# A change to a kernel

A Trainium2 kernel in raw Bass. Each change is traced through the code before it is run; then its result is given, and at the end why.

## The inputs

From the reference program:

~~~python
kernel_name = 'mk_decoder_preln_d1_seqx_r2_f2cef7'
~~~

The reference program's inputs, by name, type and shape:

~~~text
x: float32 [8, 224, 512]
ctx_1024: float32 [8, 750, 512]
mask_1x1xSxS2_fk0: float32 [1, 1, 224, 750]
L0_attn_qkv_w: float32 [1536, 512]
L0_attn_proj_w: float32 [512, 512]
L0_attn_proj_b: float32 [512]
L0_attn_curvature: float32 [1, 4, 1, 1]
L0_xattn_Wq: float32 [512, 512]
L0_xattn_bq: float32 [512]
L0_xattn_Wk: float32 [512, 512]
L0_xattn_bk: float32 [512]
L0_xattn_Wv: float32 [512, 512]
L0_xattn_bv: float32 [512]
L0_xattn_Wo: float32 [512, 512]
L0_xattn_bo: float32 [512]
L0_ffn_w_q: float32 [512, 2048]
L0_ffn_bn_gamma: float32 [2048]
L0_ffn_bn_beta: float32 [2048]
L0_ffn_keys: float32 [8, 128, 2, 128]
L0_ffn_down_embed: float32 [16384, 512]
L0_ffn_up_embed: float32 [16384, 512]
~~~

## The kernel

This version passes the check below. Parts that the changes do not touch are left out, as marked.

~~~python
from contextlib import ExitStack
import concourse.bass as bass
from concourse import mybir
F32 = mybir.dt.float32
U32 = mybir.dt.uint32
ALU = mybir.AluOpType
ACT = mybir.ActivationFunctionType
AX_X = mybir.AxisListType.X
B, S, D = 8, 224, 512
SC = 750
H, HD = 16, 32
N_SDPA, N_HYP, N_COS = 6, 4, 6
N_DOT = N_SDPA + N_COS
HEADS = (*range(N_SDPA), *range(N_SDPA + N_HYP, H), *range(N_SDPA, N_SDPA + N_HYP))
P = 128
KC = D // P
TT = 112
NT = S // TT
CT, NC = 125, SC // 125
HC = SC // 2
HB = 3 * TT
NU = NT * H
HYW = TT + S
LN_EPS = 1e-5
NEG = -3.0e38
SQRT_HD = float(HD) ** 0.5
def spread(ap, axis, n):
    ap = ap.unsqueeze(axis)
    shape = list(ap.shape)
    shape[axis] = n
    return ap.to_broadcast(shape)
class Steps:
    def __init__(self, sem, per):
        self.sem, self.per = sem, per
    def at(self, b, n):
        return b * self.per + n
def self_units():
    return ([(t, h) for t in range(NT) for h in range(N_DOT)]
            + [(t, h) for t in range(NT) for h in range(N_DOT, H)])
UNITS = self_units()
N_SDOT = NT * N_DOT
# ... lines 42 to 44 left out
def build_attention(nc, a, x2_dram):
    with ExitStack() as ctx:
        def sb(name, shape, dt=F32):
            return ctx.enter_context(nc.sbuf_tensor(name, shape, dt))
        def psum(name, shape):
            return ctx.enter_context(nc.psum_tensor(name, shape, F32))
        def sem(name):
            return ctx.enter_context(nc.semaphore(name))
        def steps(name, per):
            return Steps(sem(name), per)
# ... lines 55 to 65 left out
        rot_cos = sb("rot_cos", [TT, NT, HD])
        rot_sin = sb("rot_sin", [TT, NT, HD])
        curv = sb("curv", [P, N_HYP])
# ... lines 69 to 73 left out
        neg_curv = sb("neg_curv", [P, N_HYP])
        inv_curv = sb("inv_curv", [P, N_HYP])
        root_inv_curv = sb("root_inv_curv", [P, N_HYP])
        norm_add = sb("norm_add", [TT, N_COS + N_HYP])
        factor = sb("factor", [TT, 2 * NT, H])
# ... lines 79 to 84 left out
        act_t = sb("act_t", [P, KC, S])
        stats = sb("stats", [TT, NT, 6])
        mean_var = sb("mean_var", [TT, NT, 2])
        var_eps = sb("var_eps", [TT, NT])
        rstd = sb("rstd", [TT, NT])
        qk = sb("qk", [TT, 2 * NT, D + P])
        sums = sb("sums", [TT, 2 * NT, N_COS + N_HYP])
# ... lines 92 to 98 stand in the diff
        prob = ring[:, 3:6, :]
        room = prob.rearrange("p i n -> p (i n)")
        rot_a = room[:, 0:2 * D].rearrange("p (i n) -> p i n", i=2)
        rot_b = room[:, 2 * D:4 * D].rearrange("p (i n) -> p i n", i=2)
        squares = neg_s[:, 0:2, 0:(N_COS + N_HYP) * HD]
        arg = neg_s[:, :, S:S + N_HYP * TT]
        hyp = qk[:, 0:3, 0:N_HYP * TT]
# ... lines 106 to 111 left out
        inv_spread = keys_t[:].rearrange("p c s -> p (c s)")[:, 0:NT * KC * TT].rearrange("p (t n) -> p t n", t=NT)
        ps_s = [psum(f"ps_s{i}", [P, 2, 512]) for i in range(2)]
        bank = [ps_s[0][:, 0, :], ps_s[0][:, 1, :], ps_s[1][:, 0, :], ps_s[1][:, 1, :]]
        ps_t = [psum(f"ps_t{i}", [P, 512]) for i in range(2)]
        ps_o = [psum(f"ps_o{i}", [P, 512]) for i in range(2)]
        def hyp_part(blocks, t, hh):
            return blocks[:, t:2 * t + 1, hh * TT:(hh + 1) * TT]
# ... lines 119 to 150 left out
        hyp_done = steps("hyp_done", N_HYP * NT)
        arg_ready = steps("arg_ready", N_HYP * NT)
# ... lines 153 to 158 left out
        s_done = steps("s_done", N_SDOT)
# ... lines 160 to 183 left out
        def head_rows_of(h):
            return slice(HD * (h % 4), HD * (h % 4 + 1))
# ... lines 186 to 194 left out
        def _(sp):
            def weight(dst, src, loaded):
                sp.dma_start(dst[:], src.rearrange("(c p) n -> p c n", p=P)).then_inc(loaded, 16)
# ... lines 198 to 210 left out
        def _(pe):
            def k_group(b, g, n):
                c, part = g // 2, g % 2
                for kc in range(KC):
                    mm = nc.tensor.matmul(bank[n % 4][:, 0:HC], w_k[:, kc, c * P:(c + 1) * P],
                                          ctx_t[:, kc, part * HC:(part + 1) * HC],
                                          start=(kc == 0), stop=(kc == KC - 1))
                mm.then_inc(k_done.sem, 1)
            def act_transpose(b, t):
                for c in range(KC):
                    mm = nc.tensor.transpose(ps_t[t][:, c * TT:(c + 1) * TT], x_n[:, t, c * P:(c + 1) * P],
                                             ident[0:TT, 0:TT])
                mm.then_inc(act_tr.sem, 1)
            def spread_sums(b, k):
                pe.wait_ge(inv_ready.sem, inv_ready.at(b, k + 1))
                for t in range(NT):
                    for c in range(KC):
                        mm = nc.tensor.matmul(ps_t[t][:, c * TT:(c + 1) * TT], head_rows[:, t * KC + c, :], inv_sum[:],
                                              start=True, stop=True)
                    mm.then_inc(inv_spread_done.sem, 1)
            def project(out, w, t, done):
                for kc in range(KC):
                    mm = nc.tensor.matmul(out[0:TT, :], act_t[:, kc, t * TT:(t + 1) * TT], w[:, kc, :],
                                          start=(kc == 0), stop=(kc == KC - 1))
                mm.then_inc(done.sem, 1)
            def v_step(b, m):
                j, kc = m // KC, m % KC
                if kc == 0:
                    if j < 2:
                        pe.wait_ge(arg_ready.sem, arg_ready.at(b, N_HYP * NT))
                    else:
                        pe.wait_ge(v_ready.sem, v_ready.at(b, j - 1))
                mm = nc.tensor.matmul(bank[2 + j % 2][0:CT, :], ctx_t[:, kc, j * CT:(j + 1) * CT], w_v[:, kc, :],
                                      start=(kc == 0), stop=(kc == KC - 1))
                if kc == KC - 1:
                    mm.then_inc(v_done.sem, 1)
            pe.wait_ge(w_k_in, 16)
            pe.wait_ge(pool_consts, 3)
            with pe.Fori(0, B) as b:
# ... lines 250 to 256 left out
                for j in range(3 * NT):
                    t, part = j // 3, j % 3
                    if part == 0:
# ... lines 260 to 264 left out
                    for kc in range(KC):
                        mm = nc.tensor.matmul(bank[j % 4][0:TT, :], act_t[:, kc, t * TT:(t + 1) * TT],
                                              w_qkv[:, kc, part * D:(part + 1) * D],
                                              start=(kc == 0), stop=(kc == KC - 1))
                    mm.then_inc(qkv_done.sem, 1)
                for g, last in zip(range(4, 7), ((vs_ready, 1), (rot_parts, 3), (rot_parts, 4))):
                    pe.wait_ge(last[0].sem, last[0].at(b, last[1]))
                    k_group(b, g, g + 2)
                for g in range(3 * NT):
# ... lines 274 to 284 left out
                    for c in range(KC if r < 2 else 2):
                        src = qk[:, 2 * t + r, c * P:(c + 1) * P] if r < 2 else qk[:, 2 * t + c, D:D + P]
                        mm = nc.tensor.transpose(ps_t[g % 2][:, c * TT:(c + 1) * TT], src, ident[0:TT, 0:TT])
                    mm.then_inc(qk_tr.sem, 1)
                pe.wait_ge(q_turned.sem, q_turned.at(b, 2 * NT))
                pe.wait_ge(k_turned.sem, k_turned.at(b, NT))
                pe.wait_ge(k_ready.sem, k_ready.at(b, 2 * KC))
                for g in range(N_HYP * NT):
                    t, hh = g // N_HYP, g % N_HYP
# ... lines 294 to 303 stand in the diff
                    nk = (t + 1) * TT
                    if u < 2:
# ... lines 306 to 314 stand in the diff
                    if u >= 2:
                        pe.wait_ge(pt_ready.sem, pt_ready.at(b, u - 1))
                    for j in range(t + 1):
                        mm = nc.tensor.transpose(ps_t[u % 2][0:TT, j * TT:(j + 1) * TT],
                                                 prob[:, u % 3, j * TT:(j + 1) * TT], ident[0:TT, 0:TT])
                    mm.then_inc(p_tr.sem, 1)
                def weigh(u):
                    t, h = UNITS[u]
                    pe.wait_ge(pt_ready.sem, pt_ready.at(b, u + 1))
                    for j in range(t + 1):
                        mm = nc.tensor.matmul(out_t(t, h), v_s[:, j, h * HD:(h + 1) * HD],
                                              prob_t[0:TT, u % 2, j * TT:(j + 1) * TT], start=(j == 0), stop=(j == t))
                    mm.then_inc(pv_done.sem, 1)
# ... lines 328 to 339 left out
                nc.tensor.transpose(ps_t[0][0:NU, 0:TT], row_sum[:], ident[0:TT, 0:TT]).then_inc(sum_tr.sem, 1)
# ... lines 341 to 343 left out
                for t in range(NT):
                    pe.wait_ge(act_ready.sem, act_ready.at(b, NT + t + 1))
                    project(ps_o[t], w_proj, t, proj_done)
# ... lines 347 to 353 left out
                for c in range(KC):
                    for kc in range(KC):
                        mm = nc.tensor.matmul(bank[c][:, 0:S], w_q[:, kc, c * P:(c + 1) * P], act_t[:, kc, :],
                                              start=(kc == 0), stop=(kc == KC - 1))
                    mm.then_inc(q2_done.sem, 1)
                def cross_scores(p):
                    if p >= 1:
                        pe.wait_ge(cs_masked.sem, cs_masked.at(b, 2 * p))
                    for part in range(2):
                        for u in (2 * p, 2 * p + 1):
                            t, h = u // H, u % H
                            rows = head_rows_of(h)
                            mm = nc.tensor.matmul(ps_s[u % 2][0:TT, part, 0:HC], q_t[rows, h // 4, t * TT:(t + 1) * TT],
                                                  k_t[rows, h // 4, part * HC:(part + 1) * HC], start=True, stop=True)
                            if part == 1:
                                mm.then_inc(cs_done.sem, 1)
                def cross_turn(u):
                    pe.wait_ge(cp_ready.sem, cp_ready.at(b, u + 1))
                    for i in range(2):
                        if u >= 1:
                            pe.wait_ge(cpt_ready.sem, cpt_ready.at(b, 2 * u - 1 + i))
                        for j in range(3):
                            o = (3 * i + j) * CT
                            mm = nc.tensor.transpose(ps_t[i][0:CT, j * TT:(j + 1) * TT], ring[:, u % 6, o:o + CT],
                                                     ident[0:TT, 0:TT])
                        mm.then_inc(cp_tr.sem, 1)
                def cross_weigh(p):
                    for j in range(NC):
                        if j % 3 == 0:
                            pe.wait_ge(cpt_ready.sem, cpt_ready.at(b, 4 * p + 2 + j // 3 + 1))
                        for u in (2 * p, 2 * p + 1):
                            t, h = u // H, u % H
                            mm = nc.tensor.matmul(out_t(t, h), v_c[:, j, h * HD:(h + 1) * HD],
                                                  prob_t[0:CT, u % 2, j * TT:(j + 1) * TT], start=(j == 0),
                                                  stop=(j == NC - 1))
                    mm.then_inc(cpv_done.sem, 1)
# ... lines 390 to 399 left out
                nc.tensor.transpose(ps_t[0][0:NU, 0:TT], row_sum[:], ident[0:TT, 0:TT]).then_inc(sum_tr.sem, 1)
# ... lines 401 to 405 left out
        def _(dve):
# ... lines 407 to 414 left out
            nc.vector.drain()
# ... lines 416 to 418 left out
            nc.vector.drain().then_inc(consts, 1)
            def norm(b, src, k):
                for t in range(NT):
                    nc.vector.bn_stats(stats[:, t, :], src[:, t, :])
                nc.vector.drain()
                for t in range(NT):
                    nc.vector.bn_aggr(mean_var[:, t, :], stats[:, t, :])
                nc.vector.drain()
# ... lines 427 to 429 left out
                for t in range(NT):
                    nc.vector.tensor_scalar(x_n[:, t, :], src[:, t, :], mean_var[:, t, 0:1], rstd[:, t:t + 1],
                                            ALU.subtract, ALU.mult).then_inc(xn_ready.sem, 1)
# ... lines 433 to 441 left out
            def inverses(b, k):
                dve.wait_ge(sum_tr.sem, sum_tr.at(b, k + 1))
                nc.vector.reciprocal(inv_sum[:], ps_t[0][0:NU, 0:TT]).then_inc(inv_ready.sem, 1)
            def outputs(b, k):
# ... lines 446 to 448 left out
                nc.vector.drain()
# ... lines 450 to 454 left out
            with dve.Fori(0, B) as b:
# ... lines 456 to 459 left out
                for r in range(2 * NT):
                    t, part = r // 2, r % 2
# ... lines 462 to 470 left out
                    for s in range(2):
                        last = nc.vector.tensor_tensor(parts[:, :, s, :], src[:, :, 1 - s, :],
                                                       spread(rot_sin[:, t, s * HD // 2:(s + 1) * HD // 2], 1, H),
                                                       ALU.mult)
                    last.then_inc(rot_parts.sem, 1)
                for r in range(2 * NT):
                    dve.wait_ge(sq_ready.sem, sq_ready.at(b, r + 1))
                    nc.vector.tensor_reduce(sums[:, r, :], squares[:, r % 2, :].rearrange("p (h d) -> p h d", d=HD),
                                            AX_X, ALU.add).then_inc(sq_used.sem, 1)
                nc.vector.drain()
# ... lines 481 to 487 left out
                nc.vector.drain()
                nc.vector.reciprocal(factor[:, :, N_SDPA:N_DOT], sums[:, :, 0:N_COS])
                nc.vector.drain()
                nc.vector.tensor_scalar(factor[:, 0:2 * NT:2, N_SDPA:N_DOT], factor[:, 0:2 * NT:2, N_SDPA:N_DOT],
                                        SQRT_HD, None, ALU.mult)
                nc.vector.drain()
# ... lines 494 to 502 left out
                for g in range(N_HYP * NT):
                    t, hh = g // N_HYP, g % N_HYP
                    nk = (t + 1) * TT
# ... lines 506 to 509 left out
                def shift(u):
                    t, h = UNITS[u]
                    nk, off = (t + 1) * TT, t * TT
                    if u < N_SDOT:
                        dve.wait_ge(s_done.sem, s_done.at(b, u + 1))
# ... lines 515 to 520 left out
                    nc.vector.tensor_tensor_reduce(by_tile(neg_s[:, u % 3, 0:nk]), src,
                                                   by_tile(causal[:, off:off + nk]), -1.0, 3.4e38,
                                                   ALU.add, ALU.min, neg_max[:, u:u + 1]).then_inc(s_shifted.sem, 1)
                def turned(u):
                    t, h = UNITS[u]
                    nk = (t + 1) * TT
# ... lines 527 to 531 left out
                for u in range(NU + 3):
# ... lines 533 to 536 left out
                    if RECIP_AT <= u < RECIP_AT + 6:
# ... lines 538 to 540 left out
                        part = hyp[:, i // 2, (i % 2) * 2 * TT:(i % 2 + 1) * 2 * TT]
                        nc.vector.reciprocal(part, part)
                        if i % 2 == 1:
                            nc.vector.drain()
# ... lines 545 to 557 left out
                for t in range(NT):
                    dve.wait_ge(proj_done.sem, proj_done.at(b, t + 1))
                    nc.vector.tensor_tensor(x1[:, t, :], ps_o[t][0:TT, :], x_b[:, t, :], ALU.add)\
                        .then_inc(x1_ready.sem, 1)
                nc.vector.drain()
# ... lines 563 to 567 left out
                for c in range(1, KC, 2):
                    dve.wait_ge(q2_done.sem, q2_done.at(b, c + 1))
                    nc.vector.tensor_scalar(q_t[:, c, :], bank[c][:, 0:S], bq[:, c:c + 1], None, ALU.add)\
                        .then_inc(q2_ready[1].sem, 1)
                def masked(u):
                    t = u // H
# ... lines 574 to 576 left out
                    nc.vector.scalar_tensor_tensor(ring[:, u % 6, :].rearrange("p (i n) -> p i n", i=2),
                                                   ps_s[u % 2][0:TT, :, 0:HC], 1.0 / SQRT_HD,
                                                   mask[:, t, :].rearrange("p (i n) -> p i n", i=2),
                                                   ALU.mult, ALU.mult).then_inc(cs_masked.sem, 1)
                def shifted(u):
                    t = u // H
                    dve.wait_ge(cs_masked.sem, cs_masked.at(b, u + 1))
                    dve.sem_inc(passed_dve, 1)
                    nc.vector.tensor_tensor_reduce(ring[:, u % 6, :], ring[:, u % 6, :], mask_bias[:, t, :], -1.0, 3.4e38,
                                                   ALU.add, ALU.min, neg_max[:, u:u + 1]).then_inc(cs_shifted.sem, 1)
# ... lines 587 to 593 left out
                for t in range(NT):
                    dve.wait_ge(proj_done.sem, proj_done.at(b, NT + t + 1))
                    nc.vector.tensor_tensor(x2[:, t, :], ps_o[t][0:TT, :], x_b[:, t, :], ALU.add)\
                        .then_inc(x2_ready.sem, 1)
        @block.scalar
        def _(act):
            for dst, src in ((mask, a["mask"].rearrange("(t p) s -> p t s", p=TT)),
# ... lines 601 to 605 left out
                act.dma_start(dst[:], src).then_inc(tables_in, 16)
# ... lines 607 to 609 left out
            def k_out(b, g, n):
                act.wait_ge(k_done.sem, k_done.at(b, g + 1))
                c, part = g // 2, g % 2
                nc.scalar.activation(k_t[:, c, part * HC:(part + 1) * HC], bank[n % 4][:, 0:HC], ACT.Identity,
                                     bias=bk[:, c:c + 1]).then_inc(k_ready.sem, 1)
            nc.scalar.drain().then_inc(consts, 1)
            with act.Fori(0, B) as b:
                for g in range(4):
                    k_out(b, g, g)
                for t in range(NT):
                    j = 3 * t + 2
                    act.wait_ge(qkv_done.sem, qkv_done.at(b, j + 1))
                    nc.scalar.copy(v_s[:, t, :], bank[j % 4][0:TT, :]).then_inc(vs_ready.sem, 1)
# ... lines 623 to 625 left out
                for g in range(5, 7):
                    k_out(b, g, g + 2)
                for g in range(3 * NT):
                    t, r = g // 3, g % 3
                    if r == 1:
                        continue
                    if g == 3:
# ... lines 633 to 642 stand in the diff
                    t, h = UNITS[u]
                    nk = (t + 1) * TT
                    if u == ROOT_AT:
                        act.wait_ge(hyp_sq_ready.sem, hyp_sq_ready.at(b, 1))
                        nc.scalar.activation(hyp, hyp, ACT.Sqrt).then_inc(hyp_root_ready.sem, 1)
                    if u == LN_AT:
                        act.wait_ge(hyp_sum_ready.sem, hyp_sum_ready.at(b, 1))
# ... lines 650 to 653 left out
                    nc.scalar.activation(prob[:, u % 3, 0:nk], neg_s[:, u % 3, 0:nk], ACT.Exp,
                                         bias=neg_max[:, u:u + 1], scale=-1.0,
                                         accum_out=row_sum[:, t * H + h:t * H + h + 1]).then_inc(p_ready.sem, 1)
                for c in range(0, KC, 2):
                    act.wait_ge(q2_done.sem, q2_done.at(b, c + 1))
                    nc.scalar.activation(q_t[:, c, :], bank[c][:, 0:S], ACT.Identity, bias=bq[:, c:c + 1])\
# ... lines 660 to 664 left out
                def cross_turned(u):
                    for i in range(2):
# ... lines 667 to 669 left out
                        nc.scalar.copy(prob_t[0:CT, u % 2, i * HB:(i + 1) * HB], ps_t[i][0:CT, 0:HB])\
                            .then_inc(cpt_ready.sem, 1)
                for u in range(NU):
                    cross_exp(u)
                    if u >= 1:
                        cross_turned(u - 1)
                cross_turned(NU - 1)
                act.wait_ge(x2_ready.sem, x2_ready.at(b, NT))
                act.dma_start(batch_of(x2_v, b), x2[:]).then_inc(x2_stored.sem, 16)
# ... lines 679 to 684 stand in the diff
            pool.wait_ge(pool_consts, 1)
            nc.gpsimd.affine_select(out=ident[:], in_=ident[:], compare_op=ALU.not_equal, fill=1.0, base=0,
                                    pattern=[[-1, P]], channel_multiplier=1).then_inc(pool_consts, 1)
            nc.gpsimd.affine_select(out=head_rows[:].rearrange("r k (g d) -> r k g d", d=HD),
                                    in_=head_rows[:].rearrange("r k (g d) -> r k g d", d=HD),
                                    compare_op=ALU.not_equal, fill=1.0, base=0,
                                    pattern=[[-4, NT * KC], [-1, 4], [0, HD]], channel_multiplier=1)
            nc.gpsimd.affine_select(out=causal[:, 0:TT], in_=causal[:, 0:TT], compare_op=ALU.is_ge, fill=NEG, base=0,
                                    pattern=[[-1, TT]], channel_multiplier=1)
            nc.gpsimd.affine_select(out=causal[:, TT:], in_=causal[:, TT:], compare_op=ALU.is_ge, fill=NEG, base=TT,
                                    pattern=[[-1, S]], channel_multiplier=1).then_inc(pool_consts, 1)
            pool.wait_ge(consts, 2)
            with pool.Fori(0, B) as b:
                def root(k):
                    pool.wait_ge(var_ready.sem, var_ready.at(b, k + 1))
                    nc.gpsimd.tensor_tensor(rstd[:], var_eps[:], minus_half[:], ALU.pow).then_inc(rstd_ready.sem, 1)
                root(0)
                nc.gpsimd.tensor_tensor(x_b[:], x_in[:], spread(proj_b[0:TT, :], 1, NT), ALU.add)\
                    .then_inc(xb_ready.sem, 1)
                for r in range(2 * NT):
                    pool.wait_ge(rot_parts.sem, rot_parts.at(b, r + 1))
                    nc.gpsimd.tensor_tensor(qk[:, r, 0:D], rot_a[:, r % 2, :], rot_b[:, r % 2, :], ALU.add)\
# ... lines 707 to 710 left out
                    heads = qk[:, r, N_SDPA * HD:D]
                    nc.gpsimd.tensor_tensor(squares[:, r % 2, :], heads, heads, ALU.mult).then_inc(sq_ready.sem, 1)
                pool.wait_ge(arg_ready.sem, arg_ready.at(b, N_HYP * NT))
                pool.sem_inc(passed_pool, 1)
                nc.gpsimd.tensor_scalar(hyp, arg, 1.0, None, ALU.add).then_inc(arg1_ready.sem, 1)
                pool.wait_ge(hyp_root_ready.sem, hyp_root_ready.at(b, 1))
                nc.gpsimd.tensor_tensor(hyp, hyp, arg, ALU.add).then_inc(hyp_sum_ready.sem, 1)
                pool.wait_ge(hyp_ln_ready.sem, hyp_ln_ready.at(b, 1))
                pool.sem_inc(passed_pool, 1)
                for hh in range(N_HYP):
                    part = hyp[:, :, hh * TT:(hh + 1) * TT]
                    last = nc.gpsimd.tensor_scalar(part, part, root_inv_curv[0:TT, hh:hh + 1], 1e-6, ALU.mult, ALU.add)
                last.then_inc(hyp_scaled.sem, 1)
                root(1)
                nc.gpsimd.tensor_tensor(x_b[:], x1[:], spread(bo[0:TT, :], 1, NT), ALU.add)\
                    .then_inc(x1b_ready.sem, 1)
HF = 8
KD = 128
NK = 128
TOP = 8
NF = 2 * HF
TOK = B * S
NTF = TOK // P
QC = 4
QN = TOK // QC
# ... lines 736 to 742 stand in the diff
BN_EPS = 1e-5
PICK = NTF * TOP
def build_norm(nc, x2_dram, acc, xn_all, xn_t, ident):
    with ExitStack() as ctx:
        def sb(name, shape, dt=F32):
            return ctx.enter_context(nc.sbuf_tensor("n_" + name, shape, dt))
        def sem(name):
            return ctx.enter_context(nc.semaphore("n_" + name))
# ... lines 751 to 756 left out
        ps_t = [ctx.enter_context(nc.psum_tensor(f"n_ps_t{i}", [P, 512], F32)) for i in range(2)]
# ... lines 758 to 768 left out
        def _(sp):
            for i in range(2):
                n = slice(0, 2) if i == 0 else slice(2, NTF)
# ... lines 772 to 775 left out
        def _(pool):
# ... lines 777 to 779 left out
            with pool.Fori(0, NTF // 2) as i:
# ... lines 781 to 787 left out
        def _(pe):
            pe.sem_inc(turned, 2)
            with pe.Fori(0, NTF // 2) as i:
                for s in range(2):
                    pe.wait_ge(normed, 2 * i + s + 1)
                    pe.wait_ge(turned_out, 2 * i + s + 1)
                    for c in range(KC):
                        mm = nc.tensor.transpose(ps_t[s][:, c * P:(c + 1) * P], xn[:, s, c * P:(c + 1) * P], ident[:])
                    mm.then_inc(turned, 1)
        @block.vector
        def _(dve):
            def tile(n, s, view):
                nc.vector.bn_stats(stats[:], view)
                nc.vector.drain()
                nc.vector.bn_aggr(mean_var[:], stats[:])
                nc.vector.drain()
                nc.vector.tensor_scalar(var_eps[:], mean_var[:, 1:2], LN_EPS, None, ALU.add).then_inc(var_ready, 1)
# ... lines 805 to 807 left out
                nc.vector.tensor_scalar(xn[:, s, :], view, mean_var[:, 0:1], rstd[:], ALU.subtract, ALU.mult)\
# ... lines 809 to 813 left out
            with dve.Fori(1, NTF // 2) as i:
# ... lines 815 to 817 left out
        def _(act):
            act.sem_inc(turned_out, 2)
            with act.Fori(0, NTF // 2) as i:
                for s in range(2):
                    act.wait_ge(turned, 2 * i + s + 1 + 2)
                    nc.scalar.copy(xn_t[:, :, bass.ds((2 * i + s) * P, P)],
                                   ps_t[s][:].rearrange("p (c n) -> p c n", c=KC)).then_inc(turned_out, 1)
def build_experts(nc, a, out, acc, xn_all, xn_t, ident):
    with ExitStack() as ctx:
        def sb(name, shape, dt=F32):
            return ctx.enter_context(nc.sbuf_tensor("e_" + name, shape, dt))
        def psum(name, shape):
            return ctx.enter_context(nc.psum_tensor("e_" + name, shape, F32))
        def sem(name):
            return ctx.enter_context(nc.semaphore("e_" + name))
        rows = sb("rows", [P, RING, HU, 2 * D])
        w_q = sb("w_q", [P, 2, KC, KD])
        keys = sb("keys", [P, 2, NK])
        gamma = sb("gamma", [P, NF])
        beta = sb("beta", [P, NF])
        stats = sb("stats", [P, QC, 6])
# ... lines 839 to 844 left out
        q_t = sb("q_t", [P, TOK])
        best = sb("best", [P, 2, NTF, TOP])
        best_at = sb("best_at", [P, 2, NTF, TOP], U32)
        best_at_f = sb("best_at_f", [P, 2, NTF, TOP])
        pair = q_t[:, 0:NTF * TOP * TOP].rearrange("p (t x y) -> p t x y", x=TOP, y=TOP)
        match = q_t[:].rearrange("p (t k j) -> p t k j", k=TOP, j=TOP)
        top = sb("top", [P, NTF, TOP])
        at = sb("at", [P, NTF, TOP], U32)
        at_xy = sb("at_xy", [P, 2, PICK], U32)
        at_f = sb("at_f", [P, 2, PICK])
        chosen = sb("chosen", [P, 2, PICK])
        eight = sb("eight", [P, TOP])
        soft = sb("soft", [P, NTF, TOP])
        soft_sum = sb("soft_sum", [P, NTF])
        idx_next = sb("idx_next", [P, PICK], U32)
        gate_next = sb("gate_next", [P, PICK])
        idx = sb("idx", [P, PICK], U32)
        gate = sb("gate", [P, PICK])
        hidden = sb("hidden", [P, 2, HU])
        active = sb("active", [P, 2, HU])
        weight = sb("weight", [P, 2, HU])
        diag = sb("diag", [P, TOP, P])
        ps_q = [psum(f"ps_q{i}", [P, 512]) for i in range(QC)]
# ... lines 868 to 879 left out
        soft_in = sem("soft_in")
        soft_out = sem("soft_out")
        idx_ready = sem("idx_ready")
# ... lines 883 to 891 left out
        passed_dve = sem("passed_dve")
        passed_pool = sem("passed_pool")
        def nth(head, half):
            return 2 * head + half
        def uses(slot):
            return (NV - 1 - slot) // RING + 1
        def first(head):
# ... lines 899 to 934 stand in the diff
        def _(sp):
            sp.dma_start(gamma[:], a["gamma"]).then_inc(small_in, 16)
            sp.dma_start(beta[:], a["beta"]).then_inc(small_in, 16)
            w_v = a["ffn_wq"].rearrange("(c p) (f n) -> f p c n", p=P, n=KD)
            k_v = a["keys_t"].rearrange("p (f n) -> f p n", n=NK)
            def block_in(head, half):
                f = head + half * HF
# ... lines 942 to 947 left out
            for h in range(HF - 1):
# ... lines 949 to 951 left out
            for t in range(NTF):
                sp.wait_ge(acc_done, NTF * (HF - 1) + t + 1 + 2)
                sp.dma_start(out.rearrange("b s d -> (b s) d")[t * P:(t + 1) * P, :], acc[:, t, :])\
                    .then_inc(out_stored, 16)
            sp.wait_ge(out_stored, 16 * NTF)
        @block.gpsimd
        def _(pool):
            nc.gpsimd.iota(eight[:], [[1, TOP]], channel_multiplier=0, allow_small_or_imprecise_dtypes=True)\
                .then_inc(iota_ready, 1)
            table = a["experts"]
            for h in range(HF):
                pool.wait_ge(idx_ready, h + 1)
                pool.sem_inc(passed_pool, 1)
                for v in range(NV):
                    if v % (NV // 2) == 0:
                        part = slice(v // (NV // 2) * PICK // 2, (v // (NV // 2) + 1) * PICK // 2)
                        nc.gpsimd.tensor_copy(idx[:, part], idx_next[:, part]).then_inc(idx_here, 1)
                        pool.wait_ge(idx_here, 2 * h + v // (NV // 2) + 1)
                    last = v - RING if v >= RING else v + (NV - 1 - v) // RING * RING - NV
                    pool.wait_ge(rows_used, NV * h + last + 1 + RING)
                    pool.sem_inc(passed_pool, 1)
                    for k in range(HU):
                        e = v * HU + k
                        pool.indirect_dma_start(rows[:, v % RING, k, :], None, table[:, :],
# ... lines 976 to 978 left out
        def _(pe):
            def project(head, half, c):
# ... lines 981 to 983 left out
                if not (first(head) and half == 0):
                    pe.wait_ge(q_ready, QC * (n - 1) + c + 1)
                for kc in range(KC):
                    mm = nc.tensor.matmul(ps_q[c][:, 0:QN], w_q[:, half, kc, :], xn_t[:, kc, c * QN:(c + 1) * QN],
                                          start=(kc == 0), stop=(kc == KC - 1))
                mm.then_inc(q_done, 1)
            def match_keys(head, half, g):
                n = nth(head, half)
                pe.wait_ge(q_ready, QC * n + min(g + 2, QC))
                if not (first(head) and half == 0 and g < 2):
                    pe.wait_ge(searched, NG * n + g - 1)
                for i in group(g):
                    mm = nc.tensor.matmul(ps_m[g % 2][:, (i % TPB) * NK:(i % TPB + 1) * NK],
                                          q_t[:, i * P:(i + 1) * P], keys[:, half, :], start=True, stop=True)
                mm.then_inc(sims_made, 1)
            def steps(head, k):
                for stage, half, part in PE_STEPS.get(k, ()):
# ... lines 1001 to 1008 stand in the diff
                    mm = nc.tensor.matmul(ps_out[t % 2][:], diag[:, HU * (v % ND) + k, :], rows[:, v % RING, k, D:],
                                          start=(s == 0 and k == 0), stop=(s == SPT - 1 and k == HU - 1))
                mm.then_inc(rows_used, 1)
            pe.sem_inc(rows_used, RING)
            run_heads(steps, unit, lambda: None)
        @block.vector
        def _(dve):
            def count(head, half, c):
                dve.wait_ge(q_done, QC * nth(head, half) + c + 1)
                nc.vector.bn_stats(stats[:, c, :], ps_q[c][:, 0:QN])
                if c == QC - 1:
                    nc.vector.drain()
                    nc.vector.bn_aggr(mean_var[:], stats[:].rearrange("p c n -> p (c n)"))
                    nc.vector.drain()
                    nc.vector.tensor_scalar(var_eps[:], mean_var[:, 1:2], BN_EPS, None, ALU.add).then_inc(bn_var, 1)
            def affine(head, half):
                f = head + half * HF
                dve.wait_ge(bn_std, nth(head, half) + 1)
                nc.vector.reciprocal(rstd[:], std[:])
                nc.vector.drain()
                nc.vector.tensor_tensor(scale[:], rstd[:], gamma[:, bass.ds(f, 1)], ALU.mult)
                nc.vector.drain()
                nc.vector.tensor_tensor(shift[:], mean_var[:, 0:1], scale[:], ALU.mult)
                nc.vector.drain()
                nc.vector.tensor_tensor(shift[:], beta[:, bass.ds(f, 1)], shift[:], ALU.subtract)\
                    .then_inc(affine_ready, 1)
            def search(head, half, g):
                dve.wait_ge(sims_made, NG * nth(head, half) + g + 1)
                dve.sem_inc(passed_dve, 1)
                def sims(i):
                    return ps_m[g % 2][:, (i % TPB) * NK:(i % TPB + 1) * NK]
                for i in group(g):
                    nc.vector.max(best[:, half, i, :], sims(i))
                nc.vector.drain()
# ... lines 1043 to 1086 stand in the diff
                        count(head, half, part)
                    elif stage == "affine":
                        affine(head, half)
# ... lines 1090 to 1098 stand in the diff
                dve.wait_ge(rows_used, NV * h + SPT * (t + 1) + RING)
                nc.vector.tensor_tensor(acc[:, t, :], acc[:, t, :], ps_out[t % 2][:], ALU.add).then_inc(acc_done, 1)
            def unit(h, t, s, step):
                v = SPT * t + s
                b = v % 2
                dve.wait_ge(rows_in[v % RING], 16 * HU * (uses(v % RING) * h + v // RING + 1))
                for k in range(HU):
                    down = rows[:, v % RING, k, 0:D]
                    last = nc.vector.tensor_tensor_reduce(down, down, xn_all[:, t, :], 1.0, 0.0, ALU.mult, ALU.add,
                                                          hidden[:, b, k:k + 1])
                last.then_inc(hidden_ready, 1)
                if v == 0:
# ... lines 1111 to 1120 stand in the diff
            dve.sem_inc(acc_done, 2)
            dve.wait_ge(small_in, 32)
            dve.wait_ge(iota_ready, 1)
            run_heads(steps, unit, lambda: add_rows(HF - 1, NTF - 1))
        @block.scalar
        def _(act):
            def root(head, half):
                act.wait_ge(bn_var, nth(head, half) + 1)
                nc.scalar.activation(std[:], var_eps[:], ACT.Sqrt).then_inc(bn_std, 1)
            def affine(head, half):
# ... lines 1131 to 1134 left out
                for c in range(QC):
                    nc.scalar.activation(q_t[:, c * QN:(c + 1) * QN], ps_q[c][:, 0:QN], ACT.Identity,
                                         bias=shift[:], scale=scale[:]).then_inc(q_ready, 1)
            def soften(head):
                act.wait_ge(soft_in, head + 1)
                nc.scalar.activation(soft[:], soft[:], ACT.Exp).then_inc(soft_out, 1)
            def steps(head, k):
                for stage, half, part in ACT_STEPS.get(k, ()):
                    if stage == "root":
                        root(head, half)
                    elif stage == "affine":
                        affine(head, half)
                    else:
                        soften(head)
            def unit(h, t, s, step):
                v = SPT * t + s
                b = v % 2
                act.wait_ge(hidden_ready, NV * h + v + 1)
                nc.scalar.activation(active[:, b, :], hidden[:, b, :], ACT.Gelu_apprx_tanh).then_inc(active_ready, 1)
                act.wait_ge(weight_ready, NV * h + v + 1)
                act.wait_ge(rows_used, NV * h + v - ND + 1 + RING)
# ... lines 1156 to 1163 stand in the diff
    build_attention(nc, a, x2_dram)
    with ExitStack() as ctx:
        def sb(name, shape):
            return ctx.enter_context(nc.sbuf_tensor(name, shape, F32))
        acc = sb("acc", [P, NTF, D])
        xn_all = sb("xn_all", [P, NTF, D])
        xn_t = sb("xn_t", [P, KC, TOK])
# ... lines 1171 to 1182 left out
def kernel(**inputs):
# ... lines 1184 to 1187 left out
    rows = np.concatenate([np.arange(h * HD, (h + 1) * HD) for h in HEADS])
    qkv = inputs["L0_attn_qkv_w"].reshape(3, D, D)[:, rows, :].reshape(3 * D, D)
    half = HD // 2
    freqs = np.outer(np.arange(S, dtype=np.float32),
                     1.0 / 10000.0 ** (np.arange(0, HD, 2, dtype=np.float32) / HD)).astype(np.float32)
    cos, sin = np.cos(freqs).astype(np.float32), np.sin(freqs).astype(np.float32)
    arrays = {
        "x": inputs["x"],
        "ctx_t": inputs["ctx_1024"].transpose(0, 2, 1),
        "mask": inputs["mask_1x1xSxS2_fk0"].reshape(S, SC),
        "w_qkv_t": qkv.T,
        "w_proj_t": inputs["L0_attn_proj_w"][:, rows].T,
        "proj_b": inputs["L0_attn_proj_b"],
        "curv": np.broadcast_to(inputs["L0_attn_curvature"].reshape(1, N_HYP), (P, N_HYP)),
# ... lines 1202 to 1209 left out
        "keys_t": inputs["L0_ffn_keys"].transpose(3, 2, 0, 1).reshape(KD, NF * NK),
# ... lines 1211 to 1215 left out
    out = nc.dram_tensor("out_0", (B, S, D), mb.dt.float32, kind="ExternalOutput").ap()
    build(nc, aps, out)
    return run(nc, [{"in_" + k: v for k, v in arrays.items()}], core_ids=[0]).results[0]["out_0"]
~~~

## The check

Each version is built for the chip and then run in the instruction-level simulator with its race detector on. The run must end, and the outputs must be finite and agree with the reference within bounds. A version can fail by a data race, a semaphore race, a deadlock, NaN or inf, wrong values, a read of memory that it has not written, or a refusal by the build. The simulator fills memory that was never written with NaN and refuses most reads of bytes that still belong to an earlier tile.

## Change 1, to the kernel above

~~~diff
--- before.py
+++ after.py
@@ -92,7 +92,8 @@
         norms = sb("norms", [TT, 2 * NT, N_COS + N_HYP])
         v_s = sb("v_s", [TT, NT, D])
         keys_t = sb("keys_t", [P, KC + 1, S])
-        q_t = sb("q_t", [P, KC + 1, S])
+        q_m = sb("q_m", [P, H + N_HYP, S])
+        q_t = sb("q_t", [P, KC, S])
         ring = sb("ring", [TT, 6, SC])
         neg_s = ring[:, 0:3, :]
         neg_max = sb("neg_max", [TT, NU])
@@ -294,10 +295,9 @@
                     nk = (t + 1) * TT
                     if g >= N_HYP:
                         pe.wait_ge(arg_ready.sem, arg_ready.at(b, g - N_HYP + 1))
-                    rows = head_rows_of(hh)
                     for c in (KC - 1, KC):
-                        mm = nc.tensor.matmul(bank[hh][0:TT, 0:nk], q_t[rows, c, t * TT:(t + 1) * TT],
-                                              keys_t[rows, c, 0:nk], start=(c == KC - 1), stop=(c == KC))
+                        mm = nc.tensor.matmul(bank[hh][0:TT, 0:nk], q_m[:, 4 * c + hh, t * TT:(t + 1) * TT],
+                                              keys_t[:, c, 0:nk], start=(c == KC - 1), stop=(c == KC))
                     mm.then_inc(hyp_done.sem, 1)
                 def scores(u):
                     t, h = UNITS[u]
@@ -306,9 +306,8 @@
                         pe.wait_ge(arg_ready.sem, arg_ready.at(b, N_HYP + u + 1))
                     else:
                         pe.wait_ge(s_shifted.sem, s_shifted.at(b, u - 1))
-                    rows = head_rows_of(h)
-                    nc.tensor.matmul(bank[u % 2][0:TT, 0:nk], q_t[rows, h // 4, t * TT:(t + 1) * TT],
-                                     keys_t[rows, h // 4, 0:nk], start=True, stop=True).then_inc(s_done.sem, 1)
+                    nc.tensor.matmul(bank[u % 2][0:TT, 0:nk], q_m[:, h, t * TT:(t + 1) * TT],
+                                     keys_t[:, h // 4, 0:nk], start=True, stop=True).then_inc(s_done.sem, 1)
                 def turn(u):
                     t, h = UNITS[u]
                     pe.wait_ge(p_ready.sem, p_ready.at(b, u + 1))
@@ -633,10 +632,12 @@
                         k_out(b, 7, 9)
                     act.wait_ge(qk_tr.sem, qk_tr.at(b, g + 1))
                     cols = slice(t * TT, (t + 1) * TT)
-                    if r == 0:
-                        last = nc.scalar.copy(q_t[:, 0:KC, cols], ps_t[g % 2][:, 0:KC * TT].rearrange("p (c n) -> p c n", n=TT))
-                    else:
-                        nc.scalar.copy(q_t[:, KC, cols], ps_t[g % 2][:, 0:TT])
+                    for i in range(4):
+                        rows = slice(HD * i, HD * (i + 1))
+                        dst = q_m[rows, i:H:4, cols] if r == 0 else q_m[rows, H + i:H + i + 1, cols]
+                        n = KC if r == 0 else 1
+                        last = nc.scalar.copy(dst, ps_t[g % 2][rows, 0:n * TT].rearrange("p (c n) -> p c n", n=TT))
+                    if r == 2:
                         last = nc.scalar.copy(keys_t[:, KC, cols], ps_t[g % 2][:, TT:2 * TT])
                     last.then_inc(q_turned.sem, 1)
                 for u in range(NU):
@@ -679,6 +680,7 @@
             act.wait_ge(x2_stored.sem, 16 * (B + 1))
         @block.gpsimd
         def _(pool):
+            nc.gpsimd.memset(q_m[:], 0.0)
             nc.gpsimd.memset(ident[:], 0.0)
             nc.gpsimd.memset(head_rows[:], 0.0)
             nc.gpsimd.memset(causal[:], 0.0).then_inc(pool_consts, 1)
@@ -736,7 +738,7 @@
 TPB = 4
 NG = -(-NTF // TPB)
 RING = 6
-HU = 4
+HU = TOP // 2
 SPT = TOP // HU
 NV = NTF * SPT
 ND = TOP // HU
@@ -899,36 +901,43 @@
             return head == 0
         def group(g):
             return range(g * TPB, min(NTF, (g + 1) * TPB))
-        PE_STEPS = {**{c: [("project", 0, c)] for c in range(QC)},
-                    **{6 + c: [("project", 1, c), ("match", 0, c)] for c in range(QC)},
-                    12: [("match", 1, 0), ("match", 1, 1)], 14: [("match", 1, 2), ("match", 1, 3)]}
-        DVE_STEPS = {1: [("count", 0, 0)], 2: [("count", 0, 1)], 3: [("count", 0, 2)], 4: [("count", 0, 3)],
-                     5: [("affine", 0, 0)],
-                     7: [("search", 0, 0), ("count", 1, 0)], 8: [("search", 0, 1), ("count", 1, 1)],
-                     9: [("search", 0, 2), ("count", 1, 2)], 10: [("search", 0, 3), ("count", 1, 3)],
-                     11: [("affine", 1, 0)],
-                     13: [("search", 1, 0), ("search", 1, 1)],
-                     15: [("search", 1, 2), ("search", 1, 3), ("pairs", 0, 0)], 16: [("choice", 0, 0)]}
-        ACT_STEPS = {4: [("root", 0, 0)], 5: [("affine", 0, 0)], 10: [("root", 1, 0)], 11: [("affine", 1, 0)],
-                     15: [("soften", 0, 0)]}
-        N_STEPS = 17
-        LEAD = 6
+        PE_STEPS = {0: [("project", 0, 0)], 2: [("project", 0, 1)], 4: [("project", 0, 2)], 6: [("project", 0, 3)],
+                    10: [("project", 1, 0)], 12: [("project", 1, 1)], 14: [("project", 1, 2)], 16: [("project", 1, 3)],
+                    11: [("match", 0, 0)], 13: [("match", 0, 1)], 15: [("match", 0, 2)], 17: [("match", 0, 3)],
+                    22: [("match", 1, 0)], 23: [("match", 1, 1)], 25: [("match", 1, 2)], 27: [("match", 1, 3)]}
+        DVE_STEPS = {2: [("count", 0, 0)], 4: [("count", 0, 1)], 6: [("count", 0, 2)], 8: [("count", 0, 3)],
+                     9: [("affine", 0, 0)],
+                     12: [("count", 1, 0)], 14: [("count", 1, 1)], 16: [("count", 1, 2)], 18: [("count", 1, 3)],
+                     13: [("search", 0, 0)], 15: [("search", 0, 1)], 17: [("search", 0, 2)], 19: [("search", 0, 3)],
+                     20: [("affine", 1, 0)],
+                     24: [("search", 1, 0)], 25: [("search", 1, 1)], 27: [("search", 1, 2)], 29: [("search", 1, 3)],
+                     30: [("pairs", 0, 0)], 31: [("pairs", 0, 1)], 32: [("pairs", 0, 2)],
+                     33: [("choice", 0, 0)], 34: [("choice", 0, 1)], 35: [("choice", 0, 2)], 36: [("choice", 0, 3)],
+                     37: [("choice", 0, 4)]}
+        ACT_STEPS = {8: [("root", 0, 0)], 9: [("affine", 0, 0)], 18: [("root", 1, 0)], 20: [("affine", 1, 0)],
+                     32: [("soften", 0, 0)]}
+        N_STEPS = 38
+        LEAD = 18
+        def steps_in(h, v):
+            if h == 0 and 2 * v < N_STEPS:
+                return [(1, 2 * v), (1, 2 * v + 1)]
+            found = []
+            if h > 0 and h + 1 < HF and v + LEAD < N_STEPS:
+                found.append((h + 1, v + LEAD))
+            if h + 2 < HF and v >= NV - LEAD:
+                found.append((h + 2, v - NV + LEAD))
+            return found
         def tile_before(h, t):
             return (h, t - 1) if t >= 1 else (h - 1, NTF - 1)
         def run_heads(steps, unit, finish):
             for k in range(N_STEPS):
                 steps(0, k)
-            for k in range(LEAD):
-                steps(1, k)
             for h in range(HF):
-                for t in range(NTF):
+                for v in range(NV):
                     def step():
-                        if h + 1 < HF and t + LEAD < N_STEPS:
-                            steps(h + 1, t + LEAD)
-                        if h + 2 < HF and t >= NTF - LEAD:
-                            steps(h + 2, t - NTF + LEAD)
-                    for s in range(SPT):
-                        unit(h, t, s, step)
+                        for head, k in steps_in(h, v):
+                            steps(head, k)
+                    unit(h, v // SPT, v % SPT, step)
             finish()
         block = ctx.enter_context(nc.Block())
         @block.sync
@@ -1001,8 +1010,8 @@
                     (project if stage == "project" else match_keys)(head, half, part)
             def unit(h, t, s, step):
                 v = SPT * t + s
+                step()
                 if s == 0:
-                    step()
                     pe.wait_ge(acc_done, NTF * h + t + 1)
                 for k in range(HU):
                     pe.wait_ge(diag_ready, HU * (NV * h + v) + k + 1)
@@ -1043,44 +1052,47 @@
                 for i in group(g):
                     last = nc.vector.max_index(best_at[:, half, i, :], best[:, half, i, :], sims(i))
                 last.then_inc(searched, 1)
-            def pairs(head):
-                nc.vector.drain()
-                nc.vector.tensor_tensor(pair, spread(best[:, 0], 3, TOP), spread(best[:, 1], 2, TOP), ALU.add)
-                nc.vector.tensor_copy(best_at_f[:], best_at[:])
-                nc.vector.drain()
-                for t in range(NTF):
-                    nc.vector.max(top[:, t, :], pair[:, t].rearrange("p x y -> p (x y)"))
-                nc.vector.drain()
-                for t in range(NTF):
-                    nc.vector.max_index(at[:, t, :], top[:, t, :], pair[:, t].rearrange("p x y -> p (x y)"))
-                nc.vector.tensor_tensor(soft[:], top[:], spread(top[:, :, 0], 2, TOP), ALU.subtract)\
-                    .then_inc(soft_in, 1)
-            def choice(head):
-                nc.vector.drain()
-                flat = at[:].rearrange("p t k -> p (t k)")
-                nc.vector.tensor_scalar(at_xy[:, 0, :], flat, 3, None, ALU.logical_shift_right)
-                nc.vector.tensor_scalar(at_xy[:, 1, :], flat, TOP - 1, None, ALU.bitwise_and)
-                nc.vector.drain()
-                nc.vector.tensor_copy(at_f[:], at_xy[:])
+            def pairs(head, part):
+                nc.vector.drain()
+                flat = pair.rearrange("p t x y -> p t (x y)")
+                if part == 0:
+                    nc.vector.tensor_tensor(pair, spread(best[:, 0], 3, TOP), spread(best[:, 1], 2, TOP), ALU.add)
+                    nc.vector.tensor_copy(best_at_f[:], best_at[:])
+                elif part == 1:
+                    for t in range(NTF):
+                        nc.vector.max(top[:, t, :], flat[:, t])
+                else:
+                    nc.vector.tensor_tensor(soft[:], top[:], spread(top[:, :, 0], 2, TOP), ALU.subtract)\
+                        .then_inc(soft_in, 1)
+                    for t in range(NTF):
+                        nc.vector.max_index(at[:, t, :], top[:, t, :], flat[:, t])
+            def choice(head, part):
                 nc.vector.drain()
                 found = match.rearrange("p t k j -> p (t k) j")
-                nc.vector.tensor_tensor(found, spread(at_f[:].rearrange("p s n -> p (s n)"), 2, TOP),
-                                        spread(eight[:], 1, 2 * PICK), ALU.is_equal)
-                nc.vector.drain()
-                nc.vector.tensor_tensor(match, match, spread(best_at_f[:].rearrange("p s t j -> p (s t) j"), 2, TOP),
-                                        ALU.mult)
-                nc.vector.drain()
-                nc.vector.tensor_reduce(chosen[:].rearrange("p s n -> p (s n)"), found, AX_X, ALU.add)
-                nc.vector.drain()
-                dve.wait_ge(soft_out, head + 1)
-                nc.vector.tensor_reduce(soft_sum[:], soft[:], AX_X, ALU.add)
-                nc.vector.scalar_tensor_tensor(idx_next[:], chosen[:, 0, :], float(NK), chosen[:, 1, :], ALU.mult,
-                                               ALU.add).then_inc(idx_ready, 1)
-                nc.vector.drain()
-                nc.vector.reciprocal(soft_sum[:], soft_sum[:])
-                nc.vector.drain()
-                nc.vector.tensor_tensor(gate_next[:].rearrange("p (t k) -> p t k", k=TOP), soft[:],
-                                        spread(soft_sum[:], 2, TOP), ALU.mult)
+                if part == 0:
+                    flat = at[:].rearrange("p t k -> p (t k)")
+                    nc.vector.tensor_scalar(at_xy[:, 0, :], flat, 3, None, ALU.logical_shift_right)
+                    nc.vector.tensor_scalar(at_xy[:, 1, :], flat, TOP - 1, None, ALU.bitwise_and)
+                    nc.vector.drain()
+                    nc.vector.tensor_copy(at_f[:], at_xy[:])
+                elif part == 1:
+                    nc.vector.tensor_tensor(found, spread(at_f[:].rearrange("p s n -> p (s n)"), 2, TOP),
+                                            spread(eight[:], 1, 2 * PICK), ALU.is_equal)
+                elif part == 2:
+                    nc.vector.tensor_tensor(match, match, spread(best_at_f[:].rearrange("p s t j -> p (s t) j"), 2, TOP),
+                                            ALU.mult)
+                elif part == 3:
+                    nc.vector.tensor_reduce(chosen[:].rearrange("p s n -> p (s n)"), found, AX_X, ALU.add)
+                else:
+                    nc.vector.scalar_tensor_tensor(idx_next[:], chosen[:, 0, :], float(NK), chosen[:, 1, :], ALU.mult,
+                                                   ALU.add).then_inc(idx_ready, 1)
+                    dve.wait_ge(soft_out, head + 1)
+                    nc.vector.tensor_reduce(soft_sum[:], soft[:], AX_X, ALU.add)
+                    nc.vector.drain()
+                    nc.vector.reciprocal(soft_sum[:], soft_sum[:])
+                    nc.vector.drain()
+                    nc.vector.tensor_tensor(gate_next[:].rearrange("p (t k) -> p t k", k=TOP), soft[:],
+                                            spread(soft_sum[:], 2, TOP), ALU.mult)
             def steps(head, k):
                 for stage, half, part in DVE_STEPS.get(k, ()):
                     if stage == "count":
@@ -1090,9 +1102,9 @@
                     elif stage == "search":
                         search(head, half, part)
                     elif stage == "pairs":
-                        pairs(head)
+                        pairs(head, part)
                     else:
-                        choice(head)
+                        choice(head, part)
             def add_rows(h, t):
                 if h < 0:
                     return
@@ -1111,10 +1123,9 @@
                     nc.vector.drain()
                     nc.vector.tensor_copy(gate[:], gate_next[:])
                     nc.vector.drain()
-                if s == 0:
-                    step()
                 if s == SPT - 1:
                     add_rows(*tile_before(h, t))
+                step()
                 dve.wait_ge(active_ready, NV * h + v + 1)
                 nc.vector.tensor_tensor(weight[:, b, :], active[:, b, :], gate[:, HU * v:HU * (v + 1)], ALU.mult)\
                     .then_inc(weight_ready, 1)
@@ -1156,8 +1167,7 @@
                 for k in range(HU):
                     nc.scalar.activation(diag[:, HU * (v % ND) + k, :], ident[:], ACT.Copy, scale=weight[:, b, k:k + 1])\
                         .then_inc(diag_ready, 1)
-                if s == 0:
-                    step()
+                step()
             run_heads(steps, unit, lambda: None)
 def build(nc, a, out):
     x2_dram = nc.dram_tensor("x2_dram", [TOK, D], F32, kind="Internal").ap()
~~~

### Trace

1. Hunks, in order.
- `q_m` [128, 20, 224] is added and `q_t` drops from 5 to 4 chunks.
- The hyperbolic and dot score matmuls take `q_m[:, ...]` and `keys_t[:, ...]` over all 128 partitions instead of 32 rows; banks and semaphores are kept.
- The ACT copies from `ps_t` now go to `q_m` in four 32-row blocks; `q_turned` is kept.
- `memset(q_m)` is added on Pool.
- `HU = TOP // 2`.
- New step tables, `N_STEPS` 38, `LEAD` 18, a new `steps_in`, and a `run_heads` that loops over v.
- PE `unit`: `step()` on every v, at the front.
- DVE `pairs` and `choice` are split into parts.
- DVE `unit`: `add_rows`, then `step()`, then `weight`.
- ACT `unit`: `step()` on every v, at the end.

2. Space. `q_m` takes 20*224*4 = 17920 bytes per partition and `q_t` gives back 896, so growth is 17024 bytes. The large buffers (six weights, context, masks) have their declarations in lines left out, so the total against the 208 KiB that the Trainium skill gives cannot be formed. This stays open as a risk of a build refusal.

3. Do the contents of `q_m` match the reads? For r == 0 and i = 1, `q_m[rows, i:H:4, cols]` names heads 1, 5, 9, 13 on rows 32..63, from chunks 0..3 of `ps_t`. Head h = 4c+i therefore sits on rows 32*(h%4), paired with chunk h//4 of `keys_t`. For r == 2, slot 16+i gets rows 32i. The hyperbolic matmul reads `4 * c + hh`: 12+hh for c = 3 (the last four heads, which `HEADS` makes the hyperbolic ones) and 16+hh for c = 4. The indices agree. Shapes are [32, 4, 112] and [32, 1, 112] on both sides. Starts at 0/32/64/96 match between PSUM and SBUF.

4. Do other rows stay zero, and does the memset come before the ACT writes? Only those row blocks are written in each batch, so the zeros persist. `memset(q_m)` stands ahead of the causal memset with `.then_inc(pool_consts, 1)`. Each Q7 core serves its own partitions in order, so completion of that later full-partition memset on all eight cores covers it. PE has `pe.wait_ge(pool_consts, 3)` before the loop, and ACT writes only after `qk_tr` from PE. The multiplied `keys_t` rows are all written: chunk 4 by `keys_t[:, KC, cols]`, chunks 0..3 under `k_turned`. This closes.

5. Rewrite of `q_m` in the next batch: the ACT copy waits for `qk_tr` of that batch, whose transposes follow all score matmuls of the previous batch on PE. The Trainium skill says matmuls complete in program order. `last` increments `q_turned` after the earlier ACT copies on a strict FIFO queue, twice per t, so 2*NT holds.

6. Expert constants: TOK = 1792, NTF = 14, HU = 4 (unchanged), SPT = 2, NV = 28, ND = 2, PICK = 112, NG = 4.

7. Prologue, head 0, steps 0..37, no units. Count 0,3 at k = 8 increments `bn_var`; ACT root at 8 increments `bn_std`; both engines do affine at 9. PE project of half 1 at 10 waits for `q_ready`, and match 0,2 at 15 needs search 0,0, which DVE does at 13. Match 1,2 at 25 needs search 1,0 at 24, and match 1,3 at 27 needs search 1,1 at 25. The prologue moves.

8. Head 0 units: `steps_in(0, v)` gives `[(1, 2 * v), (1, 2 * v + 1)]`. At v = 0..3 the steps are 0..7 of head 1: projects at 0, 2, 4, 6 and counts at 2, 4, 6. PE runs `step()` before its waits and DVE waits on `q_done` of those projects. No ACT step exists below 8. These trips move, as far as the printed lines show.

9. v = 4 gives steps (1, 8) and (1, 9). Can DVE finish both before ACT does its part? DVE runs, within one `step()`, `count(1, 0, 3)`, which ends with `.then_inc(bn_var, 1)`, and then `affine(1, 0)`, which opens with `dve.wait_ge(bn_std, nth(head, half) + 1)`. nth(1, 0) = 2, so it waits for `bn_std` >= 3. Head 0 has supplied 2.

10. Who supplies the third? The only printed increment is ACT's `root`: `nc.scalar.activation(std[:], var_eps[:], ACT.Sqrt).then_inc(bn_std, 1)`, at `ACT_STEPS` key 8, thus also in ACT's `step()` of unit v = 4. In ACT's unit that `step()` now comes last, after `act.wait_ge(weight_ready, NV * h + v + 1)`, which is `weight_ready` >= 5, and after the diag activations.

11. Who raises `weight_ready` to 5? DVE's unit v = 4, in the `tensor_tensor(weight[:, b, :], ...)` placed after `step()`. Units 0..3 give 4. DVE sits in `affine` ahead of that instruction. So DVE waits for ACT's root, ACT's root stands behind `weight_ready` = 5, and that stands behind DVE's affine. Both queues run in program order, so nothing can pass. The cycle is closed on every schedule.

12. Did the old tables avoid this? Old root was at 4 and affine at 5, one step per tile, so ACT reached root at the end of one tile's unit and DVE needed it in the next. The new table keeps one step apart (8, 9), but head 0 packs two per unit. The pair (18, 20) falls in v = 9 and v = 10, and soften at 32 (v = 16) precedes choice part 4 at 37 (v = 18); those are spaced.

13. Coverage of head 2. At h = 0 the branch returns for all 2*v < 38, that is v = 0..18. The lead condition `v >= NV - LEAD` starts at v = 10 with k = v - 10, so k = 0..8 for head 2 would belong to v = 10..18 and is never reached. v = 19 begins at k = 9, and h = 1 begins at k = 18. Head 2 thus lacks its first-half projects, counts and root. DVE's affine at v = 19 would wait for `bn_std` >= 5 with only 4 increments available. This is a second hang, later than the first.

14. Remaining places, briefly. `pair` and `match` alias `q_t`; head 1's last choice at v = 18 precedes head 2's affine at v = 19. `idx_next` is rewritten at v = 18, after DVE's wait on `rows_in` for a gather that Pool issues after its v = 14 copy. `soft` is summed after `soft_out`. Each part of `pairs` and `choice` opens with a drain. No race appears before v = 4.

15. Weighing. The space question of step 2 is possible only. The cycle of steps 9 to 11 is certain and stands first, at head 0, v = 4; the missing steps of head 2 would stop the kernel later. The forecast is a hang, with DVE on `bn_std` and ACT on `weight_ready`.

Verdict before the run: it deadlocks (chance of passing: 3 in 100).

### Result

The version deadlocked.

~~~text
DeadlockException: Deadlock detected!
simulate(): machine quiescent with 22 timeline(s) still parked — deadlock:
  Core 0: ACT waits for DVE, DVE waits for ACT.
  The program has branches, so an instruction said to be still to come may never run.
  Core 0: ACT is stuck at I-12256 (EventSemaphore, just before kernel.py:1168): e_weight_ready (Sem197) is 4 and must be >= 5. DVE I-9246 (TensorTensor, kernel.py:1130) would add 1, but comes 7 instructions after I-9238, where DVE is stuck; 219 more instructions would add to it.
  Core 0: DVE is stuck at I-9238 (Reciprocal, kernel.py:1036): e_bn_std (Sem179) is 2 and must be >= 3. ACT I-12262 (Activation, kernel.py:1140) would add 1, but comes 6 instructions after I-12256, where ACT is stuck; 12 more instructions would add to it.
  Core 0: SP is stuck at I-3190 (DMACopy, kernel.py:952): e_sims_made (Sem182) is 8 and must be >= 12. PE I-6599 (Matmult, kernel.py:1005) would add 1, but comes 13 instructions after I-6581, where PE is stuck; 55 more instructions would add to it.
  Core 0: 
~~~

## Trying a fix

Steps 9 to 11 found this fault: DVE waits in `affine` for `bn_std` 3 (at 2), ACT waits for `weight_ready` 5 (at 4). Keys 8 and 9 share unit v = 4; moving both `affine` entries to 10 separates them. Step 13's missing head 2 steps are mended too.

~~~diff
--- before.py
+++ after.py
@@ -907,5 +907,5 @@
                     22: [("match", 1, 0)], 23: [("match", 1, 1)], 25: [("match", 1, 2)], 27: [("match", 1, 3)]}
         DVE_STEPS = {2: [("count", 0, 0)], 4: [("count", 0, 1)], 6: [("count", 0, 2)], 8: [("count", 0, 3)],
-                     9: [("affine", 0, 0)],
+                     10: [("affine", 0, 0)],
                      12: [("count", 1, 0)], 14: [("count", 1, 1)], 16: [("count", 1, 2)], 18: [("count", 1, 3)],
                      13: [("search", 0, 0)], 15: [("search", 0, 1)], 17: [("search", 0, 2)], 19: [("search", 0, 3)],
@@ -915,12 +915,12 @@
                      33: [("choice", 0, 0)], 34: [("choice", 0, 1)], 35: [("choice", 0, 2)], 36: [("choice", 0, 3)],
                      37: [("choice", 0, 4)]}
-        ACT_STEPS = {8: [("root", 0, 0)], 9: [("affine", 0, 0)], 18: [("root", 1, 0)], 20: [("affine", 1, 0)],
+        ACT_STEPS = {8: [("root", 0, 0)], 10: [("affine", 0, 0)], 18: [("root", 1, 0)], 20: [("affine", 1, 0)],
                      32: [("soften", 0, 0)]}
         N_STEPS = 38
         LEAD = 18
         def steps_in(h, v):
+            found = []
             if h == 0 and 2 * v < N_STEPS:
-                return [(1, 2 * v), (1, 2 * v + 1)]
-            found = []
+                found += [(1, 2 * v), (1, 2 * v + 1)]
             if h > 0 and h + 1 < HF and v + LEAD < N_STEPS:
                 found.append((h + 1, v + LEAD))
~~~

ACT finishes root at the end of v = 4 and DVE needs it at v = 5. PE's project at key 10 waits for ACT's affine of the same unit, which needs `rows_used` only through v = 3. Head 2 now gets steps 0 to 8 at v = 10 to 18, beside head 1's steps 20 to 37; `q_ready` guards `ps_q`. The left-out SP waits likely load head 2's weights in time. They are the main risk. Chance of passing: 86 in 100.

The patched version passed the check.

The run confirms that the three edits together pass the check; the patched version was not run on a chip. They cure the cycle at head 0, v = 4. No run kept the old `steps_in` with the moved `affine` entries, so the second hang stays an argument from the code. The patch places each first-half `affine` one unit later from head 1 on. Calling `root` before ACT's wait on `weight_ready` is another place to mend the cycle. The forecast guessed at the left-out SP waits, and marked that as likely.

## Why change 1 failed

The deciding rule comes from the code: each engine meets its waits in program order, so a wait inside `step()` must not depend, directly or through a third engine, on an increment that another engine reaches only after a wait which the waiting engine itself satisfies later in its program. PE's wait at key 10 for ACT's `affine` of the same unit is sound, since ACT needs nothing there that PE issues after that wait. On a chip the same two waits would hang; the Trainium skill lists unsatisfiable semaphore waits as a cause of hangs. Before the change, with `LEAD = 6`, the first-half `root` and `affine` of heads 0 and 1 ran before any unit. The other pairs of heads 1 and up ran at one step per tile, which kept `root` and `affine` in different units.

The trace in hindsight. The forecast was right, and steps 9 to 11 decided it. Step 13's second fault also recounts from the code, but it was not run by itself; the patched version mends it together with the first. Step 2's open space doubt is settled, since the version was built and simulated. Step 4's "full-partition memset" of `causal` rests on a declaration left out, and the pairing of `causal[:, off:off + nk]` with the 112-partition `neg_s` speaks against it; the later `affine_select` over the 128-row `ident`, which PE's `pe.wait_ge(pool_consts, 3)` also covers, supports the same conclusion. Part of step 8 rests on lines left out.

To carry over. When a schedule packs two steps into one unit, check each cross-engine pair that lands in the same unit against where each engine calls `step()` relative to that unit's own semaphore exchange. Also count that every head still receives every step from 0 to `N_STEPS` - 1.
